# Ordering of the staged FFN weights against the gate sweep, PSUM placement of the bound and mismatch reductions, and extra waits on the Pool queue

A Trainium2 kernel in raw Bass, reviewed for correctness before it was run.

## The reference

~~~python
import numpy as np
import jax
import jax.numpy as jnp
def _softmax(x, axis=-1):
    return jax.nn.softmax(x, axis=axis)
def _gelu(x):
    return jax.nn.gelu(x, approximate=True)
def _silu(x):
    return jax.nn.silu(x)
def _sigmoid(x):
    return jax.nn.sigmoid(x)
def _layernorm(x, axis=-1, eps=1e-05):
    m = jnp.mean(x, axis=axis, keepdims=True)
    v = jnp.var(x, axis=axis, keepdims=True)
    return (x - m) / jnp.sqrt(v + eps)
def _scatter_add(tgt, idx, src, axis=0):
    return tgt.at[idx].add(src)
def _segment_sum(src, seg, n):
    return jax.ops.segment_sum(src, seg, n)
kernel_name = 'mk_seq_postln_d1_jaxref_r4_c9e7ab'
def setup_inputs(seed: int=0):
    np.random.seed(seed)
    _w = jnp.asarray
    def _L0_attn_setup():
        import jax, jax.numpy as jnp
        import numpy as np
        B, T, D_MODEL, D_STATE = (8, 512, 256, 64)
        key = jax.random.key(seed)
        ks = jax.random.split(key, 11)
        def lecun(k, shape):
            fan_in = shape[0]
            return jax.random.normal(k, shape, jnp.float32) / jnp.sqrt(jnp.float32(fan_in))
        return {'x': jax.random.normal(ks[0], (B, T, D_MODEL), jnp.float32), 'W_in': lecun(ks[1], (D_MODEL, D_STATE)), 'b_in': jnp.zeros((D_STATE,), jnp.float32), 'W_gate': lecun(ks[2], (D_MODEL, D_MODEL)), 'b_gate': jnp.zeros((D_MODEL,), jnp.float32), 'A': lecun(ks[3], (D_STATE, D_STATE)), 'Bm': lecun(ks[4], (D_STATE, D_STATE)), 'C': lecun(ks[5], (D_MODEL, D_STATE)), 'D': lecun(ks[6], (D_MODEL, D_STATE)), 'W_out': lecun(ks[7], (D_MODEL, D_MODEL)), 'b_out': jnp.zeros((D_MODEL,), jnp.float32)}
    _L0_attn_in = _L0_attn_setup()
    def _L0_ffn_setup():
        import jax, jax.numpy as jnp
        import numpy as np
        def _binarize(w):
            alpha = jax.lax.stop_gradient(jnp.mean(jnp.abs(w), axis=1, keepdims=True))
            bw = alpha * jnp.sign(w)
            return w + jax.lax.stop_gradient(bw - w)
        key = jax.random.key(seed)
        k1, k2, k3, k4, k5 = jax.random.split(key, 5)
        D, H = (256, 1024)
        x = jax.random.normal(k1, (64, 196, D), dtype=jnp.float32)
        w1 = jax.random.normal(k2, (H, D), dtype=jnp.float32) * 0.02
        b1 = jax.random.normal(k3, (H,), dtype=jnp.float32) * 0.02
        w2 = jax.random.normal(k4, (D, H), dtype=jnp.float32) * 0.02
        b2 = jax.random.normal(k5, (D,), dtype=jnp.float32) * 0.02
        return {'x': x, 'w1': w1, 'b1': b1, 'w2': w2, 'b2': b2}
    _L0_ffn_in = _L0_ffn_setup()
    _d = {'L0_attn_x': _L0_attn_in['x'], 'L0_attn_W_in': _L0_attn_in['W_in'], 'L0_attn_b_in': _L0_attn_in['b_in'], 'L0_attn_W_gate': _L0_attn_in['W_gate'], 'L0_attn_b_gate': _L0_attn_in['b_gate'], 'L0_attn_A': _L0_attn_in['A'], 'L0_attn_Bm': _L0_attn_in['Bm'], 'L0_attn_C': _L0_attn_in['C'], 'L0_attn_D': _L0_attn_in['D'], 'L0_attn_W_out': _L0_attn_in['W_out'], 'L0_attn_b_out': _L0_attn_in['b_out'], 'L0_ffn_w1': _L0_ffn_in['w1'], 'L0_ffn_b1': _L0_ffn_in['b1'], 'L0_ffn_w2': _L0_ffn_in['w2'], 'L0_ffn_b2': _L0_ffn_in['b2']}
    _x0 = _d['L0_attn_x']
    _d['L0_attn_x'] = jax.random.normal(jax.random.fold_in(jax.random.key(seed), 1), (2, 4096, 256), dtype=_x0.dtype)
    del _x0
    return _d
def reference(L0_attn_x, L0_attn_W_in, L0_attn_b_in, L0_attn_W_gate, L0_attn_b_gate, L0_attn_A, L0_attn_Bm, L0_attn_C, L0_attn_D, L0_attn_W_out, L0_attn_b_out, L0_ffn_w1, L0_ffn_b1, L0_ffn_w2, L0_ffn_b2):
    def _L0_attn_ref(x, W_in, b_in, W_gate, b_gate, A, Bm, C, D, W_out, b_out):
        import jax, jax.numpy as jnp
        import numpy as np
        B, T, D_MODEL, D_STATE = (8, 512, 256, 64)
        b, t, d_model = x.shape
        d_state = A.shape[0]
        u = x @ W_in + b_in
        g = jax.nn.sigmoid(x @ W_gate + b_gate)
        u_seq = jnp.swapaxes(u, 0, 1)
        g_seq = jnp.swapaxes(g, 0, 1)
        x_seq = jnp.swapaxes(x, 0, 1)
        def step(h_prev, inputs):
            u_t, g_t, x_t = inputs
            h_t = jnp.tanh(h_prev @ A + u_t @ Bm)
            y_t = h_t @ C.T + u_t @ D.T
            y_t = g_t * y_t + (1.0 - g_t) * x_t
            return (h_t, y_t)
        h0 = jnp.zeros((b, d_state), x.dtype)
        _, ys = jax.lax.scan(step, h0, xs=(u_seq, g_seq, x_seq))
        ys = jnp.swapaxes(ys, 0, 1)
        return ys @ W_out + b_out + x
    def _L0_ffn_ref(x, w1, b1, w2, b2):
        import jax, jax.numpy as jnp
        import numpy as np
        def _binarize(w):
            alpha = jax.lax.stop_gradient(jnp.mean(jnp.abs(w), axis=1, keepdims=True))
            bw = alpha * jnp.sign(w)
            return w + jax.lax.stop_gradient(bw - w)
        bw1 = _binarize(w1)
        h = jnp.einsum('bsd,hd->bsh', x, bw1) + b1
        h = jax.nn.gelu(h, approximate=False)
        bw2 = _binarize(w2)
        out = jnp.einsum('bsh,dh->bsd', h, bw2) + b2
        return out
    x = L0_attn_x
    x = _layernorm(x + _L0_attn_ref(x, L0_attn_W_in, L0_attn_b_in, L0_attn_W_gate, L0_attn_b_gate, L0_attn_A, L0_attn_Bm, L0_attn_C, L0_attn_D, L0_attn_W_out, L0_attn_b_out), axis=-1)
    x = _layernorm(x + _L0_ffn_ref(x, L0_ffn_w1, L0_ffn_b1, L0_ffn_w2, L0_ffn_b2), axis=-1)
    return x
_drawn_inputs = setup_inputs
def setup_inputs(seed=0):
    import zlib
    import numpy as np
    out = dict(_drawn_inputs(seed))
    spreads = {'L0_attn_b_in': (0.0, 0.52), 'L0_attn_b_gate': (0.0, 0.727), 'L0_attn_b_out': (0.0, 0.1)}
    factors = {'L0_ffn_b1': 8.0, 'L0_ffn_b2': 2.923}
    for name, (base, spread) in spreads.items():
        noise = np.random.default_rng([zlib.crc32(name.encode()), seed]).standard_normal(out[name].shape)
        drawn = base * np.exp(spread * noise) if base else spread * noise
        out[name] = jnp.asarray(drawn.astype(out[name].dtype))
    for name, factor in factors.items():
        out[name] = (out[name] * factor).astype(out[name].dtype)
    return out
~~~

## The kernel before

This version failed with a data race:

~~~text
RaceCondition: Single-core race (core 0)
WRITE(gT) without proper synchronization with prior op READ(gT) which is DVE instruction #101, but this WRITE is only synchronized with DVE instructions through #97.
Prior Instruction I-2270 : DVE TensorReduce out=[dt.float32@alpha2_set:[[2, 128], [1, 2]]] in=[dt.float32@gT_set+12288:[[16384, 128], [1024, 2], [1, 1024]]] op=AluOpType.add axis=AxisListType.X apply_absolute_value=True  update:S[prep_chain]++1
Current Instruction I-469 : ACT Activation out=[dt.float32@gT_set:R[Activation_tmp_467][[16384, 128], [1, 512]]] in=[dt.float32@bank0_set:[[512, 128], [1, 512]], dt.float32@b_gate_col_set:[[2, 128], [1, 1]], 1, 0] func=ActivationFunctionType.Sigmoid  update:S[gate_ready]++1
~~~

~~~python
from contextlib import ExitStack
import concourse.bass as bass
from concourse import mybir
F32 = mybir.dt.float32
F16 = mybir.dt.float16
I32 = mybir.dt.int32
ALU = mybir.AluOpType
ACT = mybir.ActivationFunctionType
AX = mybir.AxisListType
P = 128
STEPS = 4
RING = 5
LN_EPS = 1e-5
GUESS_TOLERANCE = 2.0 ** -18
X_SCALE = 1024.0
TOP = 2.0 ** 14
EXPONENT_BITS = 0x7F800000
def gated_rnn_ffn(nc, x, W_in, b_in, W_gate, b_gate, A, Bm, C, D, W_out, b_out, w1, b1, w2, b2, out):
    BATCH, T, DM = x.shape
    NS = A.shape[0]
    H = w1.shape[0]
    KD = DM // P
    HC = H // P
    CHUNKS = P // BATCH
    L = T // CHUNKS
    NB = L // STEPS
    N = STEPS * P
    assert NS == 64 and KD == 2 and L % STEPS == 0 and (NB - 1) % RING == 0 and N == 512 and HC == 8
    x_rows = x.rearrange("b (c s) d -> (b c) s d", s=L)
    out_rows = out.rearrange("b (c s) d -> (b c) s d", s=L)
    with ExitStack() as ctx:
        def sb(name, shape, dt=F32):
            return ctx.enter_context(nc.sbuf_tensor(name, shape, dt))
        def sem(name):
            return ctx.enter_context(nc.semaphore(name))
        xT = sb("xT", [P, NB, KD, N])
        gT = sb("gT", [P, NB, KD, N])
        hu = sb("hu", [P, L + 1, P])
        w_in = sb("w_in", [P, KD, P])
        w_gate = sb("w_gate", [P, KD, DM])
        w_out = sb("w_out", [P, KD, DM])
        w_rec = sb("w_rec", [P, NS])
        cd_t = sb("cd_t", [P, DM])
        w1s = sb("w1s", [P, KD, H], F16)
        w2s = sb("w2s", [P, HC, DM], F16)
        b_in_col = sb("b_in_col", [P, 1])
        b_gate_col = sb("b_gate_col", [P, KD])
        b1_col = sb("b1_col", [P, HC])
        alpha1 = sb("alpha1", [P, HC])
        alpha2 = sb("alpha2", [P, KD])
        alpha2_row = sb("alpha2_row", [P, DM])
        half_b_out = sb("half_b_out", [P, DM])
        b2_row = sb("b2_row", [P, DM])
        ident = sb("ident", [P, P])
        ident16 = sb("ident16", [P, P], F16)
        ones = sb("ones", [P, P])
        small = sb("small", [P, 32])
        neg_half = sb("neg_half", [P, STEPS])
        flag_i = sb("flag_i", [1, 1], I32)
        ysT = sb("ysT", [P, KD, N])
        x_load = sb("x_load", [P, STEPS, DM])
        x1_rows = sb("x1_rows", [P, STEPS, DM])
        hid = sb("hid", [P, 4, 2, N], F16)
        fin = sb("fin", [P, STEPS, DM])
        stats = sb("stats", [P, 2, STEPS, 6])
        moments = sb("moments", [P, 2, STEPS, 2])
        rstd = sb("rstd", [P, 2, STEPS])
        bank = [ctx.enter_context(nc.psum_tensor(f"bank{i}", [P, N], F32)) for i in range(8)]
        s_wa = sem("first_weights_in")
        s_wb = sem("gate_weights_in")
        s_wc = sem("late_weights_in")
        s_w12 = sem("ffn_weights_in")
        s_xin = [sem(f"x_block_in{i}") for i in range(RING)]
        s_const = sem("constants_ready")
        s_ident = sem("identity_steps")
        s_half = sem("exponent_ready")
        s_h0 = sem("initial_state_ready")
        s_xt = sem("x_transposed")
        s_xtr = sem("xT_ready")
        s_umm = sem("u_product")
        s_u = sem("u_ready")
        s_scan = sem("scan_product")
        s_h = sem("state_ready")
        s_guess = sem("guess_set")
        s_gmm = sem("gate_product")
        s_g = sem("gate_ready")
        s_gx = sem("gated_x_ready")
        s_cmp = sem("compare_steps")
        s_cnt = sem("mismatches_counted")
        s_flag = sem("flag_ready")
        s_rscan = sem("repair_product")
        s_rh = sem("repair_state")
        s_rguess = sem("repair_guess")
        s_done = sem("states_final")
        s_prep = sem("prep_chain")
        s_sgn = sem("signs_ready")
        s_cdp = sem("cd_transposed")
        s_cd = sem("cd_ready")
        s_wtp = sem("signs_transposed")
        s_wt = sem("sign_weights_ready")
        s_mt = sem("bound_transposed")
        s_m1 = sem("bound_reduced")
        s_mb = sem("bound_broadcast")
        s_a2p = sem("alpha2_broadcast")
        s_dg = sem("alpha2_diagonal")
        s_scale = sem("scales_ready")
        s_hb = sem("half_bias_ready")
        s_shift = sem("states_aligned")
        s_ymm = sem("y_product")
        s_t = sem("gated_y_ready")
        s_ys = sem("ys_ready")
        s_omm = sem("out_product")
        s_xl = sem("x_reloaded")
        s_xb = sem("x_plus_bias_ready")
        s_ln = sem("norm_chain")
        s_v1 = sem("first_variance_ready")
        s_rs1 = sem("first_rstd_ready")
        s_v2 = sem("second_variance_ready")
        s_rs2 = sem("second_rstd_ready")
        s_x1 = sem("x1_ready")
        s_x1t = sem("x1_transposed")
        s_xhi = sem("x1_hi_ready")
        s_xlo = sem("x1_lo_ready")
        s_x1b = sem("residual_ready")
        s_f1 = sem("hidden_product")
        s_gelu = sem("gelu_ready")
        s_hhi = sem("hidden_hi_ready")
        s_hlo = sem("hidden_lo_ready")
        s_f2 = sem("ffn_product")
        s_fin = sem("ffn_sum_ready")
        s_r2 = sem("ffn_residual_ready")
        s_or = sem("out_ready")
        s_st = sem("out_stored")
        def xrow_buf(slot):
            return gT[:, slot].rearrange("p k n -> p (k n)").rearrange("p (s d) -> p s d", d=DM)
        def rows_of(buf, n):
            return buf[:, n].rearrange("p k n -> p (k n)").rearrange("p (s d) -> p s d", d=DM)
        x1T = xT[:, :, :, :].rearrange("p b k n -> p b (k n)").bitcast(F16).rearrange(
            "p b (h s k r) -> p b h s k r", h=2, s=STEPS, k=KD)
        w1_stage = gT[:, NB - 2:NB].rearrange("p b k n -> p (b k n)").rearrange("p (j d) -> p j d", d=DM)
        w2_stage = gT[:, NB - 4:NB - 2].rearrange("p b k n -> p (b k n)").rearrange("p (k h) -> p k h", k=KD)
        w1_sgn = hid[:, 0:2].rearrange("p a b n -> p (a b n)").rearrange("p (j d) -> p j d", d=DM)
        w2_sgn = hid[:, 2:4].rearrange("p a b n -> p (a b n)").rearrange("p (k h) -> p k h", k=KD)
        neg_w1 = ysT[:, :, :].rearrange("p k n -> p (k n)").bitcast(F16).rearrange("p (j d) -> p j d", d=DM)
        neg_w2 = fin[:, :, :].rearrange("p a b -> p (a b)").bitcast(F16).rearrange("p (k h) -> p k h", k=KD)
        cd_stage = x1_rows[:, 0:1, :].rearrange("p a (k n) -> p (a k) n", k=KD)
        diag = x1_rows[:, 1:2, :].rearrange("p a (k n) -> p (a k) n", k=KD)
        end_state = hu[0:NS, L, :].rearrange("p (b c) -> p b c", b=BATCH)[:, :, 0:CHUNKS - 1]
        guess = hu[0:NS, 0, :].rearrange("p (b c) -> p b c", b=BATCH)[:, :, 1:CHUNKS]
        gap = x_load[0:NS, 0, 0:P - BATCH].rearrange("p (b c) -> p b c", b=BATCH)
        gap_max = small[0:NS, 0:1]
        gap_flag = small[0:NS, 1:2]
        bound = small[:, 2:2 + HC]
        bound_max = small[:, 10:11]
        bound_all = small[0:1, 11:12]
        inv_scale = small[:, 12:13]
        hid_scale = small[:, 13:14]
        bound_pow = small[:, 14:15]
        abs_b1 = small[:, 16:16 + HC]
        block = ctx.enter_context(nc.Block())
        @block.sync
        def _(sp):
            for j in range(RING):
                sp.dma_start(xrow_buf(j), x_rows[:, j * STEPS:(j + 1) * STEPS, :]).then_inc(s_xin[j], 16)
            with sp.Fori(0, (NB - 1) // RING - 1) as i:
                for q in range(RING):
                    sp.wait_ge(s_xt, i * (RING * STEPS) + (q + 1) * STEPS)
                    sp.dma_start(xrow_buf(q), x_rows[:, bass.ds(i * (RING * STEPS) + (RING + q) * STEPS, STEPS), :]
                                 ).then_inc(s_xin[q], 16)
            sp.wait_ge(s_xt, (NB - RING) * STEPS)
            sp.dma_start(xrow_buf(0), x_rows[:, L - STEPS:L, :]).then_inc(s_xin[0], 16)
            sp.wait_ge(s_xt, L - 2 * STEPS)
            sp.dma_start(w1_stage, w1.rearrange("(p j) d -> p j d", j=HC)).then_inc(s_w12, 16)
            sp.dma_start(w2_stage, w2.rearrange("(k p) h -> p k h", p=P)).then_inc(s_w12, 16)
            sp.wait_ge(s_done, 1)
            sp.dma_start(x_load[:, :, :], x_rows[:, 0:STEPS, :]).then_inc(s_xl, 16)
            sp.wait_ge(s_xb, 1)
            sp.dma_start(x_load[:, :, :], x_rows[:, STEPS:2 * STEPS, :]).then_inc(s_xl, 16)
            with sp.Fori(0, NB - 2) as i:
                sp.wait_ge(s_xb, i + 2)
                sp.dma_start(x_load[:, :, :], x_rows[:, bass.ds((i + 2) * STEPS, STEPS), :]).then_inc(s_xl, 16)
                sp.wait_ge(s_or, i + 1)
                sp.dma_start(out_rows[:, bass.ds(i * STEPS, STEPS), :], rows_of(gT, i)).then_inc(s_st, 16)
            for n in range(NB - 2, NB):
                sp.wait_ge(s_or, n + 1)
                sp.dma_start(out_rows[:, n * STEPS:(n + 1) * STEPS, :], rows_of(gT, n)).then_inc(s_st, 16)
            sp.wait_ge(s_st, 16 * NB)
        @block.gpsimd
        def _(pool):
            pool.memset(ident[:, :], 0.0).then_inc(s_ident, 1)
            pool.memset(hu[0:NS, 0, :], 0.0).then_inc(s_h0, 1)
            pool.memset(w_in[:, :, 0:NS], 0.0).then_inc(s_h0, 1)
            pool.memset(ones[:, :], 1.0).then_inc(s_const, 1)
            pool.memset(neg_half[:, :], -0.5).then_inc(s_half, 1)
            pool.wait_ge(s_ident, 1)
            pool.affine_select(out=ident[:, :], in_=ident[:, :], compare_op=ALU.not_equal, fill=1.0, base=0,
                               pattern=[[-1, P]], channel_multiplier=1).then_inc(s_const, 1)
            pool.wait_ge(s_const, 2)
            pool.tensor_copy(ident16[:, :], ident[:, :]).then_inc(s_const, 1)
            pool.dma_start(cd_stage[:, :, 0:NS], C.rearrange("(k p) s -> p k s", p=P)).then_inc(s_wc, 16)
            pool.dma_start(cd_stage[:, :, NS:2 * NS], D.rearrange("(k p) s -> p k s", p=P)).then_inc(s_wc, 16)
            pool.dma_start(w_out[:, :, :], W_out.rearrange("(k p) m -> p k m", p=P)).then_inc(s_wc, 16)
            pool.dma_start(b1_col[:, :], b1.rearrange("(p j) -> p j", j=HC)).then_inc(s_wc, 16)
            pool.dma_start(half_b_out[:, :], b_out.partition_broadcast(P)).then_inc(s_wc, 16)
            pool.dma_start(b2_row[:, :], b2.partition_broadcast(P)).then_inc(s_wc, 16)
            def align(n):
                for s in range(STEPS):
                    done = pool.tensor_copy(hu[0:NS, bass.ds(n * STEPS + s, 1), :],
                                            hu[0:NS, bass.ds(n * STEPS + s + 1, 1), :])
                done.then_inc(s_shift, 1)
            def mix(n, first=False):
                for m in range(KD):
                    if m == 0 and not first:
                        pool.wait_ge(s_omm, n * 2)
                    pool.wait_ge(s_t, n * KD + m + 1)
                    pool.tensor_tensor(ysT[:, m, :], gT[:, n, m, :], xT[:, n, m, :], ALU.subtract).then_inc(s_ys, 1)
            def add_bias(n):
                pool.wait_ge(s_xl, n * 16 + 16)
                pool.tensor_tensor(x1_rows[:, :, :], x_load[:, :, :],
                                   half_b_out[:, None, :].broadcast_to([P, STEPS, DM]), ALU.add).then_inc(s_xb, 1)
            def residual(n):
                pool.wait_ge(s_x1, n * 2 + 2)
                pool.tensor_tensor(rows_of(gT, n), x1_rows[:, :, :],
                                   b2_row[:, None, :].broadcast_to([P, STEPS, DM]), ALU.add).then_inc(s_x1b, 1)
            def second_sum(n):
                pool.wait_ge(s_fin, n * STEPS + STEPS)
                pool.wait_ge(s_x1b, n + 1)
                pool.tensor_tensor(rows_of(gT, n), fin[:, :, :], rows_of(gT, n), ALU.add).then_inc(s_r2, 1)
            def first_rstd(n, pair):
                pool.wait_ge(s_v1, n * 2 + pair + 1)
                pool.tensor_tensor(rstd[:, 0, 2 * pair:2 * pair + 2], rstd[:, 0, 2 * pair:2 * pair + 2],
                                   neg_half[:, 0:2], ALU.pow).then_inc(s_rs1, 1)
            def second_rstd(n):
                pool.wait_ge(s_v2, n + 1)
                pool.tensor_tensor(rstd[:, 1, :], rstd[:, 1, :], neg_half[:, :], ALU.pow).then_inc(s_rs2, 1)
            def iteration(n, stage_a, final, last_a=False):
                if final:
                    second_sum(n - 1)
                if stage_a:
                    mix(n + 1)
                if final:
                    second_rstd(n - 1)
                if stage_a:
                    for pair in range(2):
                        first_rstd(n + 1, pair)
                    if not last_a:
                        align(n + 2)
                    residual(n + 1)
                    if not last_a:
                        pool.wait_ge(s_x1t, n * 2 + 4)
                        pool.wait_ge(s_x1b, n + 2)
                        add_bias(n + 2)
            pool.wait_ge(s_half, 1)
            pool.wait_ge(s_done, 1)
            align(0)
            pool.wait_ge(s_hb, 1)
            add_bias(0)
            mix(0, first=True)
            for pair in range(2):
                first_rstd(0, pair)
            align(1)
            residual(0)
            pool.wait_ge(s_x1t, 2)
            pool.wait_ge(s_x1b, 1)
            add_bias(1)
            iteration(0, True, False)
            with pool.Fori(1, NB - 2) as i:
                iteration(i, True, True)
            iteration(NB - 2, True, True, last_a=True)
            iteration(NB - 1, False, True)
            second_sum(NB - 1)
            second_rstd(NB - 1)
        @block.scalar
        def _(act):
            act.dma_start(w_in[:, :, NS:P], W_in.rearrange("(k p) s -> p k s", p=P)).then_inc(s_wa, 16)
            act.dma_start(w_rec[0:NS, :], A).then_inc(s_wa, 16)
            act.dma_start(w_rec[NS:P, :], Bm).then_inc(s_wa, 16)
            act.dma_start(b_in_col[NS:P, :], b_in.rearrange("(s a) -> s a", a=1)).then_inc(s_wa, 16)
            act.dma_start(w_gate[:, :, :], W_gate.rearrange("(k p) m -> p k m", p=P)).then_inc(s_wb, 16)
            act.dma_start(b_gate_col[:, :], b_gate.rearrange("(k p) -> p k", p=P),
                          allow_slow_non_contiguous=True).then_inc(s_wb, 16)
            with act.Fori(0, NB) as j:
                for s in range(STEPS):
                    act.wait_ge(s_scan, j * STEPS + s + 1)
                    nc.scalar.activation(hu[0:NS, bass.ds(j * STEPS + s + 1, 1), :],
                                         bank[6 + s % 2][0:NS, None, 0:P], ACT.Tanh).then_inc(s_h, 1)
            with act.Fori(0, NB) as j:
                for s in range(STEPS):
                    act.wait_ge(s_scan, j * STEPS + L + s + 1)
                    nc.scalar.activation(hu[0:NS, bass.ds(j * STEPS + s + 1, 1), :],
                                         bank[6 + s % 2][0:NS, None, 0:P], ACT.Tanh).then_inc(s_h, 1)
                    if s % 2:
                        m = s // 2
                        if m == 0:
                            act.wait_ge(s_wb, 32)
                        act.wait_ge(s_gmm, j * KD + m + 1)
                        nc.scalar.activation(gT[:, j, m, :], bank[m][:, :], ACT.Sigmoid,
                                             bias=b_gate_col[:, m:m + 1]).then_inc(s_g, 1)
            for w in range(4):
                act.wait_ge(s_wtp, w + 1)
                src = bank[w][:, :].bitcast(F16)
                if w < 2:
                    nc.scalar.activation(w1s[:, w, :], src, ACT.Copy).then_inc(s_wt, 1)
                else:
                    nc.scalar.activation(w2s[:, (w - 2) * 4:(w - 1) * 4, :].rearrange("p j d -> p (j d)"), src,
                                         ACT.Copy).then_inc(s_wt, 1)
            act.wait_ge(s_wc, 96)
            nc.scalar.mul(half_b_out[:, :], half_b_out[:, :], 0.5).then_inc(s_hb, 1)
            act.wait_ge(s_flag, 1)
            differ = act.value_load(flag_i[0:1, 0:1], min_val=0, max_val=NS)
            with act.If(differ):
                with act.Fori(0, CHUNKS) as r:
                    with act.Fori(0, L // 2) as j:
                        for s in range(2):
                            act.wait_ge(s_rscan, r * L + j * 2 + s + 1)
                            nc.scalar.activation(hu[0:NS, bass.ds(j * 2 + s + 1, 1), :],
                                                 bank[6 + s][0:NS, None, 0:P], ACT.Tanh).then_inc(s_rh, 1)
            def x1_hi(n, pair):
                act.wait_ge(s_x1t, n * 2 + pair + 1)
                nc.scalar.activation(
                    x1T[:, n, 0, 2 * pair:2 * pair + 2].rearrange("p s k r -> p (s k r)"),
                    bank[6 + pair][:, :], ACT.Copy, scale=X_SCALE).then_inc(s_xhi, 1)
            def iteration(n, stage_a, first=False):
                for c in range(HC):
                    b = bank[4 + c % 2]
                    act.wait_ge(s_f1, n * HC + c + 1)
                    nc.scalar.activation(b[:, :], b[:, :], ACT.Gelu, bias=b1_col[:, c:c + 1],
                                         scale=alpha1[:, c:c + 1]).then_inc(s_gelu, 1)
                    act.wait_ge(s_gelu, n * HC + c + 1)
                    if not (first and c < 4):
                        act.wait_ge(s_f2, n * HC + c - 3)
                    nc.scalar.activation(hid[:, c % 4, 0, :], b[:, :], ACT.Copy,
                                         scale=hid_scale[:, 0:1]).then_inc(s_hhi, 1)
                    if stage_a and c >= HC - 2:
                        x1_hi(n + 1, c - (HC - 2))
            act.wait_ge(s_scale, 1)
            x1_hi(0, 0)
            x1_hi(0, 1)
            iteration(0, True, first=True)
            with act.Fori(1, NB - 1) as i:
                iteration(i, True)
            iteration(NB - 1, False)
        @block.tensor
        def _(pe):
            def transpose_step(j, s, slot, wait_bank):
                if wait_bank:
                    pe.wait_ge(s_xtr, j * STEPS - STEPS + s + 1)
                for k in range(KD):
                    done = nc.tensor.transpose(bank[s][:, k * P:(k + 1) * P],
                                               xrow_buf(slot)[:, s, k * P:(k + 1) * P], ident[:, :])
                done.then_inc(s_xt, 1)
            def u_half(j, half, wait_bank):
                pe.wait_ge(s_xtr, j * STEPS + 2 * half + 2)
                if wait_bank:
                    pe.wait_ge(s_u, j * 2 - 2 + half + 1)
                for k in range(KD):
                    done = nc.tensor.matmul(bank[4 + half][:, 0:N // 2], w_in[:, k, :],
                                            xT[:, j, k, half * (N // 2):(half + 1) * (N // 2)],
                                            start=(k == 0), stop=(k == KD - 1))
                done.then_inc(s_umm, 1)
            def scan_step(t, parity, done_sem):
                nc.tensor.matmul(bank[6 + parity][0:NS, 0:P], w_rec[:, :], hu[:, t, :],
                                 start=True, stop=True).then_inc(done_sem, 1)
            pe.wait_ge(s_const, 3)
            pe.wait_ge(s_xin[0], 16)
            for s in range(STEPS):
                transpose_step(0, s, 0, False)
            pe.wait_ge(s_wa, 64)
            pe.wait_ge(s_h0, 2)
            for half in range(2):
                u_half(0, half, False)
            def sweep0_block(j, slot, arrived, first):
                for s in range(STEPS):
                    t = j * STEPS + s
                    pe.wait_ge(s_u, j * 2 + s // 2 + 1)
                    if not (first and s == 0):
                        pe.wait_ge(s_h, t)
                    scan_step(t, s % 2, s_scan)
                    if slot is not None:
                        if s == 0:
                            pe.wait_ge(s_xin[slot], arrived)
                        if s < 2:
                            transpose_step(j + 1, 2 * s, slot, True)
                            transpose_step(j + 1, 2 * s + 1, slot, True)
                        else:
                            u_half(j + 1, s - 2, True)
            for q in range(RING):
                sweep0_block(q, (q + 1) % RING, 16 * ((q + 1) // RING + 1), q == 0)
            with pe.Fori(1, (NB - 1) // RING) as i:
                for q in range(RING):
                    sweep0_block(i * RING + q, (q + 1) % RING, i * 16 + 16 * ((q + 1) // RING + 1), False)
            sweep0_block(NB - 1, None, 0, False)
            pe.wait_ge(s_wb, 32)
            pe.wait_ge(s_guess, 1)
            def sweep1_block(j, first):
                for s in range(STEPS):
                    pe.wait_ge(s_h, j * STEPS + L + s)
                    scan_step(j * STEPS + s, s % 2, s_scan)
                    m, k = divmod(s, 2)
                    if k == 0 and not first:
                        pe.wait_ge(s_g, j * KD - KD + m + 1)
                    done = nc.tensor.matmul(bank[m][:, :], w_gate[:, k, m * P:(m + 1) * P], xT[:, j, k, :],
                                            start=(k == 0), stop=(k == KD - 1))
                    if k == KD - 1:
                        done.then_inc(s_gmm, 1)
            sweep1_block(0, True)
            with pe.Fori(1, NB) as j:
                sweep1_block(j, False)
            pe.wait_ge(s_wc, 96)
            for k in range(KD):
                done = nc.tensor.transpose(bank[4][:, k * P:(k + 1) * P], cd_stage[:, k, :], ident[:, :])
            done.then_inc(s_cdp, 1)
            pe.wait_ge(s_sgn, 2)
            pe.wait_ge(s_g, NB * KD)
            for k in range(KD):
                for j in range(HC):
                    done = nc.tensor.transpose(bank[k][:, :].bitcast(F16)[:, j * P:(j + 1) * P],
                                               w1_sgn[:, j, k * P:(k + 1) * P], ident16[:, :])
                done.then_inc(s_wtp, 1)
            for j in range(HC):
                for k in range(KD):
                    at = (j % 4) * DM + k * P
                    done = nc.tensor.transpose(bank[2 + j // 4][:, :].bitcast(F16)[:, at:at + P],
                                               w2_sgn[:, k, :].rearrange("p (q j) -> p q j", j=HC)[:, :, j],
                                               ident16[:, :])
                if j % 4 == 3:
                    done.then_inc(s_wtp, 1)
            pe.wait_ge(s_dg, 2)
            for k in range(KD):
                done = nc.tensor.matmul(bank[5][:, k * P:(k + 1) * P], ones[:, :], diag[:, k, :], start=True, stop=True)
            done.then_inc(s_a2p, 1)
            pe.wait_ge(s_prep, 4)
            nc.tensor.transpose(bank[4][0:1, 3 * P:4 * P], bound_max, ident[:, :]).then_inc(s_mt, 1)
            pe.wait_ge(s_m1, 1)
            nc.tensor.matmul(bank[4][:, 2 * P:2 * P + 1], ones[0:1, :], bound_all, start=True, stop=True).then_inc(s_mb, 1)
            pe.wait_ge(s_cmp, 3)
            nc.tensor.matmul(bank[6][0:1, 2 * P:2 * P + 1], gap_flag, ones[0:NS, 0:1], start=True, stop=True).then_inc(s_cnt, 1)
            pe.wait_ge(s_flag, 1)
            differ = pe.value_load(flag_i[0:1, 0:1], min_val=0, max_val=NS)
            with pe.If(differ):
                with pe.Fori(0, CHUNKS) as r:
                    with pe.Fori(0, L // 2) as j:
                        for s in range(2):
                            pe.wait_ge(s_rguess, r + 1)
                            pe.wait_ge(s_rh, r * L + j * 2 + s)
                            scan_step(j * 2 + s, s, s_rscan)
            def y_products(n, first=False):
                pe.wait_ge(s_shift, n + 1)
                if not first:
                    pe.wait_ge(s_xlo, n * 2)
                for m in range(KD):
                    nc.tensor.matmul(bank[6 + m][:, :], cd_t[:, m * P:(m + 1) * P],
                                     hu[:, bass.ds(n * STEPS, STEPS), :].rearrange("p s r -> p (s r)"),
                                     start=True, stop=True).then_inc(s_ymm, 1)
            def out_products(n, pair):
                if pair == 0:
                    pe.wait_ge(s_ys, n * KD + KD)
                for e in range(2):
                    tile = 2 * pair + e
                    for k in range(KD):
                        done = nc.tensor.matmul(bank[6 + pair][:, e * DM:(e + 1) * DM],
                                                ysT[:, k, tile * P:(tile + 1) * P], w_out[:, k, :],
                                                start=(k == 0), stop=(k == KD - 1))
                done.then_inc(s_omm, 1)
            def x1_transposes(n, pair):
                pe.wait_ge(s_x1, n * 2 + pair + 1)
                for e in range(2):
                    for k in range(KD):
                        at = (e * KD + k) * P
                        done = nc.tensor.transpose(bank[6 + pair][:, at:at + P],
                                                   x1_rows[:, 2 * pair + e, k * P:(k + 1) * P], ident[:, :])
                done.then_inc(s_x1t, 1)
            def hidden(n, c, first=False):
                if c == 0:
                    pe.wait_ge(s_xlo, n * 2 + 2)
                if not (first and c < 2):
                    pe.wait_ge(s_hlo, n * HC + c - 1)
                for k in range(KD):
                    for part in range(2):
                        done = nc.tensor.matmul(bank[4 + c % 2][:, :], w1s[:, k, c * P:(c + 1) * P],
                                                x1T[:, n, part, :, k, :],
                                                start=(k == 0 and part == 0), stop=(k == KD - 1 and part == 1))
                done.then_inc(s_f1, 1)
            def ffn_out(n, c, first=False):
                pe.wait_ge(s_hlo, n * HC + c + 1)
                if c == 0 and not first:
                    pe.wait_ge(s_fin, n * STEPS)
                for tile in range(STEPS):
                    for part in range(2):
                        done = nc.tensor.matmul(bank[tile][:, 0:DM], hid[:, c % 4, part, tile * P:(tile + 1) * P],
                                                w2s[:, c, :], start=(c == 0 and part == 0),
                                                stop=(c == HC - 1 and part == 1))
                done.then_inc(s_f2, 1)
            def iteration(n, stage_a, first=False):
                for c in range(HC):
                    if stage_a and c in (3, 4):
                        out_products(n + 1, c - 3)
                    if stage_a and c in (6, 7):
                        x1_transposes(n + 1, c - 6)
                    hidden(n, c, first)
                    if stage_a and c == 0:
                        y_products(n + 1)
                    if c >= 2:
                        ffn_out(n, c - 2, first)
                ffn_out(n, HC - 2)
                ffn_out(n, HC - 1)
            pe.wait_ge(s_cd, 1)
            y_products(0, first=True)
            for pair in range(2):
                out_products(0, pair)
            for pair in range(2):
                x1_transposes(0, pair)
            pe.wait_ge(s_wt, 4)
            pe.wait_ge(s_scale, 1)
            iteration(0, True, first=True)
            with pe.Fori(1, NB - 1) as i:
                iteration(i, True)
            iteration(NB - 1, False)
        @block.vector
        def _(dve):
            def x_out(j, s):
                dve.wait_ge(s_xt, j * STEPS + s + 1)
                nc.vector.tensor_copy(xT[:, j, :, s * P:(s + 1) * P],
                                      bank[s][:, 0:DM].rearrange("p (k r) -> p k r", k=KD)).then_inc(s_xtr, 1)
            def u_out(j, half):
                dve.wait_ge(s_umm, j * 2 + half + 1)
                nc.vector.tensor_scalar(
                    hu[NS:P, bass.ds(j * STEPS + half * 2, 2), :],
                    bank[4 + half][NS:P, 0:N // 2].rearrange("p (s r) -> p s r", r=P),
                    b_in_col[NS:P, :], None, ALU.add).then_inc(s_u, 1)
            dve.wait_ge(s_wa, 64)
            with dve.Fori(0, NB) as j:
                for s in range(STEPS):
                    x_out(j, s)
                for half in range(2):
                    u_out(j, half)
            dve.wait_ge(s_h, L)
            nc.vector.tensor_copy(guess, end_state).then_inc(s_guess, 1)
            dve.wait_ge(s_w12, 32)
            nc.vector.tensor_scalar(neg_w1, w1_stage, 0.0, None, ALU.is_lt)
            nc.vector.tensor_scalar(neg_w2, w2_stage, 0.0, None, ALU.is_lt)
            nc.vector.tensor_reduce(alpha1[:, :], w1_stage, AX.X, ALU.add, apply_absolute_value=True)
            nc.vector.tensor_reduce(alpha2[:, :], w2_stage, AX.X, ALU.add, apply_absolute_value=True).then_inc(s_prep, 1)
            dve.wait_ge(s_prep, 1)
            nc.vector.scalar_tensor_tensor(out=w1_sgn, in0=w1_stage, scalar=0.0, in1=neg_w1, op0=ALU.is_gt,
                                           op1=ALU.subtract).then_inc(s_sgn, 1)
            nc.vector.scalar_tensor_tensor(out=w2_sgn, in0=w2_stage, scalar=0.0, in1=neg_w2, op0=ALU.is_gt,
                                           op1=ALU.subtract).then_inc(s_sgn, 1)
            dve.wait_ge(s_const, 3)
            dve.wait_ge(s_wc, 96)
            for k in range(KD):
                nc.vector.tensor_scalar(diag[:, k, :], ident[:, :], alpha2[:, k:k + 1], 1.0 / H, ALU.mult,
                                        ALU.mult).then_inc(s_dg, 1)
            nc.vector.scalar_tensor_tensor(out=abs_b1, in0=b1_col[:, :], scalar=-1.0, in1=b1_col[:, :], op0=ALU.mult,
                                           op1=ALU.max).then_inc(s_prep, 1)
            dve.wait_ge(s_prep, 2)
            nc.vector.tensor_tensor(bound, alpha1[:, :], abs_b1, ALU.add).then_inc(s_prep, 1)
            dve.wait_ge(s_prep, 3)
            nc.vector.tensor_reduce(bound_max, bound, AX.X, ALU.max).then_inc(s_prep, 1)
            nc.vector.tensor_scalar(alpha1[:, :], alpha1[:, :], 1.0 / (DM * X_SCALE), None, ALU.mult).then_inc(s_prep, 1)
            with dve.Fori(0, NB) as j:
                dve.wait_ge(s_g, j * KD + KD)
                nc.vector.scalar_tensor_tensor(
                    out=xT[:, j].rearrange("p k n -> p (k n)"), in0=gT[:, j].rearrange("p k n -> p (k n)"),
                    scalar=-1.0, in1=xT[:, j].rearrange("p k n -> p (k n)"), op0=ALU.add,
                    op1=ALU.mult).then_inc(s_gx, 1)
            dve.wait_ge(s_h, 2 * L)
            nc.vector.tensor_tensor(gap, end_state, guess, ALU.subtract).then_inc(s_cmp, 1)
            dve.wait_ge(s_cmp, 1)
            nc.vector.tensor_reduce(gap_max, gap, AX.XY, ALU.max, apply_absolute_value=True).then_inc(s_cmp, 1)
            dve.wait_ge(s_cmp, 2)
            nc.vector.tensor_scalar(gap_flag, gap_max, GUESS_TOLERANCE, None, ALU.is_gt).then_inc(s_cmp, 1)
            dve.wait_ge(s_cdp, 1)
            nc.vector.tensor_copy(cd_t[:, :], bank[4][:, 0:DM]).then_inc(s_cd, 1)
            dve.wait_ge(s_mt, 1)
            nc.vector.tensor_reduce(bound_all, bank[4][0:1, 3 * P:4 * P], AX.X, ALU.max).then_inc(s_m1, 1)
            dve.wait_ge(s_mb, 1)
            nc.vector.tensor_scalar(bound_pow, bank[4][:, 2 * P:2 * P + 1], 2.0 ** -100, None, ALU.max).then_inc(s_prep, 1)
            dve.wait_ge(s_prep, 6)
            nc.vector.tensor_single_scalar(bound_pow.bitcast(I32), bound_pow.bitcast(I32), EXPONENT_BITS,
                                           ALU.bitwise_and).then_inc(s_prep, 1)
            dve.wait_ge(s_prep, 7)
            nc.vector.tensor_scalar(inv_scale, bound_pow, 1.0 / TOP, None, ALU.mult).then_inc(s_prep, 1)
            dve.wait_ge(s_prep, 8)
            nc.vector.reciprocal(hid_scale, inv_scale).then_inc(s_prep, 1)
            dve.wait_ge(s_a2p, 1)
            nc.vector.tensor_scalar(alpha2_row[:, :], bank[5][:, 0:DM], inv_scale, None, ALU.mult).then_inc(s_prep, 1)
            dve.wait_ge(s_prep, 10)
            dve.wait_ge(s_cnt, 1)
            nc.vector.tensor_copy(flag_i[:, :], bank[6][0:1, 2 * P:2 * P + 1]).then_inc(s_flag, 1)
            dve.wait_ge(s_flag, 1)
            differ = dve.value_load(flag_i[0:1, 0:1], min_val=0, max_val=NS)
            with dve.If(differ):
                with dve.Fori(0, CHUNKS) as r:
                    dve.wait_ge(s_rh, r * L)
                    nc.vector.tensor_copy(guess, end_state).then_inc(s_rguess, 1)
                dve.wait_ge(s_rh, CHUNKS * L)
            dve.wait_ge(s_gx, NB)
            nc.vector.tensor_copy(small[:, 31:32], inv_scale).then_inc(s_done, 1)
            nc.vector.tensor_copy(small[:, 30:31], inv_scale).then_inc(s_scale, 1)
            def gate_y(n, m):
                dve.wait_ge(s_ymm, n * KD + m + 1)
                nc.vector.tensor_tensor(gT[:, n, m, :], bank[6 + m][:, :], gT[:, n, m, :], ALU.mult).then_inc(s_t, 1)
            def row_stats(which, rows, tiles, at, done_sem):
                for t in tiles:
                    done = nc.vector.bn_stats(stats[:, which, t, :], rows[:, t, :])
                done.then_inc(s_ln, 1)
                dve.wait_ge(s_ln, at + 1)
                nc.vector.memset(small[:, 29:30], 0.0)
                for t in tiles:
                    done = nc.vector.bn_aggr(moments[:, which, t, :], stats[:, which, t, :])
                done.then_inc(s_ln, 1)
                dve.wait_ge(s_ln, at + 2)
                lo, hi = tiles[0], tiles[-1] + 1
                nc.vector.tensor_scalar(rstd[:, which, lo:hi], moments[:, which, lo:hi, 1], LN_EPS, None,
                                        ALU.add).then_inc(done_sem, 1)
            def normalise(which, rows, tiles, done_sem):
                for t in tiles:
                    done = nc.vector.tensor_scalar(rows[:, t, :], rows[:, t, :], moments[:, which, t, 0:1],
                                                   rstd[:, which, t:t + 1], ALU.subtract, ALU.mult)
                done.then_inc(done_sem, 1)
            FIRST = 3
            SECOND = 2
            PER = 2 * FIRST + SECOND
            def first_stats(n, pair, at):
                dve.wait_ge(s_omm, n * 2 + pair + 1)
                dve.wait_ge(s_xb, n + 1)
                for e in range(2):
                    t = 2 * pair + e
                    done = nc.vector.scalar_tensor_tensor(out=x1_rows[:, t, :], in0=x1_rows[:, t, :], scalar=2.0,
                                                          in1=bank[6 + pair][:, e * DM:(e + 1) * DM], op0=ALU.mult,
                                                          op1=ALU.add)
                done.then_inc(s_ln, 1)
                dve.wait_ge(s_ln, at + 1)
                row_stats(0, x1_rows, (2 * pair, 2 * pair + 1), at + 1, s_v1)
            def first_norm(n, pair):
                dve.wait_ge(s_rs1, n * 2 + pair + 1)
                normalise(0, x1_rows, (2 * pair, 2 * pair + 1), s_x1)
            def second_stats(n, at):
                dve.wait_ge(s_r2, n + 1)
                row_stats(1, rows_of(gT, n), range(STEPS), at, s_v2)
            def second_norm(n):
                dve.wait_ge(s_rs2, n + 1)
                normalise(1, rows_of(gT, n), range(STEPS), s_or)
            def x1_lo(n, pair):
                dve.wait_ge(s_xhi, n * 2 + pair + 1)
                nc.vector.scalar_tensor_tensor(
                    out=x1T[:, n, 1, 2 * pair:2 * pair + 2].rearrange("p s k r -> p (s k r)"),
                    in0=bank[6 + pair][:, :], scalar=X_SCALE,
                    in1=x1T[:, n, 0, 2 * pair:2 * pair + 2].rearrange("p s k r -> p (s k r)"),
                    op0=ALU.mult, op1=ALU.subtract).then_inc(s_xlo, 1)
            def hidden_lo(n, c):
                dve.wait_ge(s_hhi, n * HC + c + 1)
                nc.vector.scalar_tensor_tensor(out=hid[:, c % 4, 1, :], in0=bank[4 + c % 2][:, :],
                                               scalar=hid_scale[:, 0:1], in1=hid[:, c % 4, 0, :], op0=ALU.mult,
                                               op1=ALU.subtract).then_inc(s_hlo, 1)
            def ffn_scale(n):
                dve.wait_ge(s_f2, n * HC + HC)
                for t in range(STEPS):
                    nc.vector.tensor_tensor(fin[:, t, :], bank[t][:, 0:DM], alpha2_row[:, :], ALU.mult).then_inc(s_fin, 1)
            def iteration(n, stage_a, final, at):
                if final:
                    ffn_scale(n - 1)
                if stage_a:
                    for m in range(KD):
                        gate_y(n + 1, m)
                for c in range(HC):
                    hidden_lo(n, c)
                    if final and c == 1:
                        second_stats(n - 1, at)
                        at = at + SECOND
                    if stage_a and c in (2, 3):
                        first_stats(n + 1, c - 2, at)
                        at = at + FIRST
                    if final and c == 3:
                        second_norm(n - 1)
                    if stage_a and c in (4, 5):
                        first_norm(n + 1, c - 4)
                    if stage_a and c >= HC - 2:
                        x1_lo(n + 1, c - (HC - 2))
            for m in range(KD):
                gate_y(0, m)
            first_stats(0, 0, 0)
            first_stats(0, 1, FIRST)
            first_norm(0, 0)
            first_norm(0, 1)
            x1_lo(0, 0)
            x1_lo(0, 1)
            iteration(0, True, False, 2 * FIRST)
            with dve.Fori(1, NB - 1) as i:
                iteration(i, True, True, i * PER + (4 * FIRST - PER))
            at = 4 * FIRST + (NB - 2) * PER
            iteration(NB - 1, False, True, at)
            ffn_scale(NB - 1)
            second_stats(NB - 1, at + SECOND)
            second_norm(NB - 1)
_INS = ['L0_attn_x', 'L0_attn_W_in', 'L0_attn_b_in', 'L0_attn_W_gate', 'L0_attn_b_gate', 'L0_attn_A', 'L0_attn_Bm',
        'L0_attn_C', 'L0_attn_D', 'L0_attn_W_out', 'L0_attn_b_out', 'L0_ffn_w1', 'L0_ffn_b1', 'L0_ffn_w2', 'L0_ffn_b2']
def kernel(**inputs):
    import numpy as _np
    import concourse.bacc as _bacc
    from concourse import mybir as _mybir
    from concourse.bass_utils import run_bass_kernel_spmd as _run
    nc = _bacc.Bacc("TRN2", target_bir_lowering=False, num_devices=1)
    arrays, args = {}, []
    for name in _INS:
        a = _np.ascontiguousarray(inputs[name])
        arrays[f"in_{name}"] = a
        args.append(nc.dram_tensor(f"in_{name}", a.shape, _mybir.dt.from_np(a.dtype), kind="ExternalInput").ap())
    shape = arrays["in_L0_attn_x"].shape
    args.append(nc.dram_tensor("out_rows", shape, _mybir.dt.float32, kind="ExternalOutput").ap())
    gated_rnn_ffn(nc, *args)
    r = _run(nc, [arrays], core_ids=[0])
    return r.results[0]["out_rows"]
~~~

## The change

The kernel keeps raw w1 and w2 in the last four blocks of `gT` until their signs and row sums are taken, so the gate sweep on the Activation engine is split and pauses before those blocks until both sign tensors exist. The bound reduction moves from bank 4 to bank 7 and the mismatch count stays in bank 6 but moves to column 0, both after the last tanh has read those banks. The Pool state shift now counts and waits per copy, and a constant wait is placed between Pool operations.

~~~diff
--- before.py
+++ after.py
@@ -136,10 +136,11 @@
         def rows_of(buf, n):
             return buf[:, n].rearrange("p k n -> p (k n)").rearrange("p (s d) -> p s d", d=DM)
         x1T = xT[:, :, :, :].rearrange("p b k n -> p b (k n)").bitcast(F16).rearrange(
             "p b (h s k r) -> p b h s k r", h=2, s=STEPS, k=KD)
+        STAGED = 4
         w1_stage = gT[:, NB - 2:NB].rearrange("p b k n -> p (b k n)").rearrange("p (j d) -> p j d", d=DM)
-        w2_stage = gT[:, NB - 4:NB - 2].rearrange("p b k n -> p (b k n)").rearrange("p (k h) -> p k h", k=KD)
+        w2_stage = gT[:, NB - STAGED:NB - 2].rearrange("p b k n -> p (b k n)").rearrange("p (k h) -> p k h", k=KD)
         w1_sgn = hid[:, 0:2].rearrange("p a b n -> p (a b n)").rearrange("p (j d) -> p j d", d=DM)
         w2_sgn = hid[:, 2:4].rearrange("p a b n -> p (a b n)").rearrange("p (k h) -> p k h", k=KD)
         neg_w1 = ysT[:, :, :].rearrange("p k n -> p (k n)").bitcast(F16).rearrange("p (j d) -> p j d", d=DM)
         neg_w2 = fin[:, :, :].rearrange("p a b -> p (a b)").bitcast(F16).rearrange("p (k h) -> p k h", k=KD)
@@ -156,8 +157,10 @@
         inv_scale = small[:, 12:13]
         hid_scale = small[:, 13:14]
         bound_pow = small[:, 14:15]
         abs_b1 = small[:, 16:16 + HC]
+        def apart(eng):
+            eng.wait_ge(s_const, 3)
         block = ctx.enter_context(nc.Block())
         @block.sync
         def _(sp):
             for j in range(RING):
@@ -202,36 +205,44 @@
             pool.dma_start(w_out[:, :, :], W_out.rearrange("(k p) m -> p k m", p=P)).then_inc(s_wc, 16)
             pool.dma_start(b1_col[:, :], b1.rearrange("(p j) -> p j", j=HC)).then_inc(s_wc, 16)
             pool.dma_start(half_b_out[:, :], b_out.partition_broadcast(P)).then_inc(s_wc, 16)
             pool.dma_start(b2_row[:, :], b2.partition_broadcast(P)).then_inc(s_wc, 16)
-            def align(n):
+            def align(n, first=False):
                 for s in range(STEPS):
-                    done = pool.tensor_copy(hu[0:NS, bass.ds(n * STEPS + s, 1), :],
-                                            hu[0:NS, bass.ds(n * STEPS + s + 1, 1), :])
-                done.then_inc(s_shift, 1)
+                    if not (first and s == 0):
+                        apart(pool)
+                        pool.wait_ge(s_shift, n * STEPS + s)
+                    pool.tensor_copy(hu[0:NS, bass.ds(n * STEPS + s, 1), :],
+                                     hu[0:NS, bass.ds(n * STEPS + s + 1, 1), :]).then_inc(s_shift, 1)
             def mix(n, first=False):
                 for m in range(KD):
                     if m == 0 and not first:
+                        apart(pool)
                         pool.wait_ge(s_omm, n * 2)
                     pool.wait_ge(s_t, n * KD + m + 1)
                     pool.tensor_tensor(ysT[:, m, :], gT[:, n, m, :], xT[:, n, m, :], ALU.subtract).then_inc(s_ys, 1)
             def add_bias(n):
+                apart(pool)
                 pool.wait_ge(s_xl, n * 16 + 16)
                 pool.tensor_tensor(x1_rows[:, :, :], x_load[:, :, :],
                                    half_b_out[:, None, :].broadcast_to([P, STEPS, DM]), ALU.add).then_inc(s_xb, 1)
             def residual(n):
+                apart(pool)
                 pool.wait_ge(s_x1, n * 2 + 2)
                 pool.tensor_tensor(rows_of(gT, n), x1_rows[:, :, :],
                                    b2_row[:, None, :].broadcast_to([P, STEPS, DM]), ALU.add).then_inc(s_x1b, 1)
             def second_sum(n):
+                apart(pool)
                 pool.wait_ge(s_fin, n * STEPS + STEPS)
                 pool.wait_ge(s_x1b, n + 1)
                 pool.tensor_tensor(rows_of(gT, n), fin[:, :, :], rows_of(gT, n), ALU.add).then_inc(s_r2, 1)
             def first_rstd(n, pair):
+                apart(pool)
                 pool.wait_ge(s_v1, n * 2 + pair + 1)
                 pool.tensor_tensor(rstd[:, 0, 2 * pair:2 * pair + 2], rstd[:, 0, 2 * pair:2 * pair + 2],
                                    neg_half[:, 0:2], ALU.pow).then_inc(s_rs1, 1)
             def second_rstd(n):
+                apart(pool)
                 pool.wait_ge(s_v2, n + 1)
                 pool.tensor_tensor(rstd[:, 1, :], rstd[:, 1, :], neg_half[:, :], ALU.pow).then_inc(s_rs2, 1)
             def iteration(n, stage_a, final, last_a=False):
                 if final:
@@ -251,9 +262,9 @@
                         pool.wait_ge(s_x1b, n + 2)
                         add_bias(n + 2)
             pool.wait_ge(s_half, 1)
             pool.wait_ge(s_done, 1)
-            align(0)
+            align(0, first=True)
             pool.wait_ge(s_hb, 1)
             add_bias(0)
             mix(0, first=True)
             for pair in range(2):
@@ -283,20 +294,24 @@
                 for s in range(STEPS):
                     act.wait_ge(s_scan, j * STEPS + s + 1)
                     nc.scalar.activation(hu[0:NS, bass.ds(j * STEPS + s + 1, 1), :],
                                          bank[6 + s % 2][0:NS, None, 0:P], ACT.Tanh).then_inc(s_h, 1)
-            with act.Fori(0, NB) as j:
+            def sweep1_block(j):
                 for s in range(STEPS):
                     act.wait_ge(s_scan, j * STEPS + L + s + 1)
                     nc.scalar.activation(hu[0:NS, bass.ds(j * STEPS + s + 1, 1), :],
                                          bank[6 + s % 2][0:NS, None, 0:P], ACT.Tanh).then_inc(s_h, 1)
                     if s % 2:
                         m = s // 2
-                        if m == 0:
-                            act.wait_ge(s_wb, 32)
                         act.wait_ge(s_gmm, j * KD + m + 1)
                         nc.scalar.activation(gT[:, j, m, :], bank[m][:, :], ACT.Sigmoid,
                                              bias=b_gate_col[:, m:m + 1]).then_inc(s_g, 1)
+            act.wait_ge(s_wb, 32)
+            with act.Fori(0, NB - STAGED) as j:
+                sweep1_block(j)
+            act.wait_ge(s_sgn, 2)
+            with act.Fori(NB - STAGED, NB) as j:
+                sweep1_block(j)
             for w in range(4):
                 act.wait_ge(s_wtp, w + 1)
                 src = bank[w][:, :].bitcast(F16)
                 if w < 2:
@@ -428,14 +443,15 @@
             pe.wait_ge(s_dg, 2)
             for k in range(KD):
                 done = nc.tensor.matmul(bank[5][:, k * P:(k + 1) * P], ones[:, :], diag[:, k, :], start=True, stop=True)
             done.then_inc(s_a2p, 1)
+            pe.wait_ge(s_h, 2 * L)
             pe.wait_ge(s_prep, 4)
-            nc.tensor.transpose(bank[4][0:1, 3 * P:4 * P], bound_max, ident[:, :]).then_inc(s_mt, 1)
+            nc.tensor.transpose(bank[7][0:1, 0:P], bound_max, ident[:, :]).then_inc(s_mt, 1)
             pe.wait_ge(s_m1, 1)
-            nc.tensor.matmul(bank[4][:, 2 * P:2 * P + 1], ones[0:1, :], bound_all, start=True, stop=True).then_inc(s_mb, 1)
+            nc.tensor.matmul(bank[7][:, 0:1], ones[0:1, :], bound_all, start=True, stop=True).then_inc(s_mb, 1)
             pe.wait_ge(s_cmp, 3)
-            nc.tensor.matmul(bank[6][0:1, 2 * P:2 * P + 1], gap_flag, ones[0:NS, 0:1], start=True, stop=True).then_inc(s_cnt, 1)
+            nc.tensor.matmul(bank[6][0:1, 0:1], gap_flag, ones[0:NS, 0:1], start=True, stop=True).then_inc(s_cnt, 1)
             pe.wait_ge(s_flag, 1)
             differ = pe.value_load(flag_i[0:1, 0:1], min_val=0, max_val=NS)
             with pe.If(differ):
                 with pe.Fori(0, CHUNKS) as r:
@@ -444,9 +460,9 @@
                             pe.wait_ge(s_rguess, r + 1)
                             pe.wait_ge(s_rh, r * L + j * 2 + s)
                             scan_step(j * 2 + s, s, s_rscan)
             def y_products(n, first=False):
-                pe.wait_ge(s_shift, n + 1)
+                pe.wait_ge(s_shift, n * STEPS + STEPS)
                 if not first:
                     pe.wait_ge(s_xlo, n * 2)
                 for m in range(KD):
                     nc.tensor.matmul(bank[6 + m][:, :], cd_t[:, m * P:(m + 1) * P],
@@ -572,11 +588,11 @@
             nc.vector.tensor_scalar(gap_flag, gap_max, GUESS_TOLERANCE, None, ALU.is_gt).then_inc(s_cmp, 1)
             dve.wait_ge(s_cdp, 1)
             nc.vector.tensor_copy(cd_t[:, :], bank[4][:, 0:DM]).then_inc(s_cd, 1)
             dve.wait_ge(s_mt, 1)
-            nc.vector.tensor_reduce(bound_all, bank[4][0:1, 3 * P:4 * P], AX.X, ALU.max).then_inc(s_m1, 1)
+            nc.vector.tensor_reduce(bound_all, bank[7][0:1, 0:P], AX.X, ALU.max).then_inc(s_m1, 1)
             dve.wait_ge(s_mb, 1)
-            nc.vector.tensor_scalar(bound_pow, bank[4][:, 2 * P:2 * P + 1], 2.0 ** -100, None, ALU.max).then_inc(s_prep, 1)
+            nc.vector.tensor_scalar(bound_pow, bank[7][:, 0:1], 2.0 ** -100, None, ALU.max).then_inc(s_prep, 1)
             dve.wait_ge(s_prep, 6)
             nc.vector.tensor_single_scalar(bound_pow.bitcast(I32), bound_pow.bitcast(I32), EXPONENT_BITS,
                                            ALU.bitwise_and).then_inc(s_prep, 1)
             dve.wait_ge(s_prep, 7)
@@ -586,9 +602,9 @@
             dve.wait_ge(s_a2p, 1)
             nc.vector.tensor_scalar(alpha2_row[:, :], bank[5][:, 0:DM], inv_scale, None, ALU.mult).then_inc(s_prep, 1)
             dve.wait_ge(s_prep, 10)
             dve.wait_ge(s_cnt, 1)
-            nc.vector.tensor_copy(flag_i[:, :], bank[6][0:1, 2 * P:2 * P + 1]).then_inc(s_flag, 1)
+            nc.vector.tensor_copy(flag_i[:, :], bank[6][0:1, 0:1]).then_inc(s_flag, 1)
             dve.wait_ge(s_flag, 1)
             differ = dve.value_load(flag_i[0:1, 0:1], min_val=0, max_val=NS)
             with dve.If(differ):
                 with dve.Fori(0, CHUNKS) as r:
~~~

## The check

The check is the build for the chip, then a run in the instruction-level simulator with its race detector on. The run must end, and the outputs must be finite and agree with the reference within bounds. The ways it can end:

A. it passes
B. a data race: two accesses to the same memory (SBUF, PSUM or DRAM) that nothing orders, a PSUM bank conflict among them
C. a semaphore race: a wait that different increments can meet, or an increment or clear that is not ordered with a wait and can change what the wait sees
D. deadlock or hang: instructions wait on each other for ever, whether the build finds the cycle, the simulator stops, or the run times out
E. NaN or inf turns up in an output or on the way
F. wrong values: finite, but they differ from the reference by more than the check allows
G. a read of memory that was never written or still holds another tile's data, or an access out of bounds
H. the build refuses the kernel: no space, an operand or instruction that the hardware rules do not allow, or a check of the builder such as low-precision accumulation
I. the chip stops the program with an error

## The review, before the run

Sizes used: L=64, NB=16, CHUNKS=64, STEPS=4, HC=8.

**Staged weights in `gT` (reported race).**
- `w2_stage` is blocks 12–13 and `w1_stage` is blocks 14–15. ACT now runs blocks 0–11, then `act.wait_ge(s_sgn, 2)`, then 12–15.
- Both sign instructions are the last DVE readers of the stages. They follow `dve.wait_ge(s_prep, 1)`, which comes from the alpha2 reduction, so all six readers are covered.
- The stage DMAs are covered through `s_w12`.
- No cycle: DVE reaches `s_sgn` after `s_guess` and `s_w12`, without needing `s_g`. SP needs `s_xt` 56 of 64, which sweep 0 supplies.
- Ring slots 0–4 do not touch blocks 12–15. PE's reads of them reach ACT through `s_gmm`.
- The hoisted `s_wb` wait depends on DMAs that ACT itself queued earlier.

**Banks 4, 6 and 7.**
- The bound used to share bank 4 with the `cd_t` copy. It now uses bank 7 after `pe.wait_ge(s_h, 2 * L)`, that is 128, the last tanh.
- The transpose, `s_mt`, DVE max, `s_m1`, matmul, `s_mb` chain alternates PE and DVE on the bank, so there is no overlap. The Trainium skill's PSUM page makes any two engines on one bank and quadrant a collision.
- The count in bank 6 follows `s_cmp` 3 and is read before `s_flag`. Repair scans wait on `s_flag`. `y_products(0)` waits on `s_shift` 4, which follows `s_done`.
- `s_prep` runs 1 to 10; the waits at 1, 2, 3, 4, 6, 7, 8 and 10 match.

**Pool.**
- Copy s+1 of `align` overwrites the column that copy s reads. Each copy now increments `s_shift` and the next waits for `n * STEPS + s`. PE waits for `n * STEPS + STEPS`. Totals agree at 64.
- `apart` waits for `s_const` 3. Pool supplies all three increments before this phase, so it cannot block.

**Second phase, which the earlier run did not reach. This deserves the least trust.**
- `x1_rows`: `add_bias(n+2)` waits for `s_x1t` 2n+4 and `s_x1b` n+2; DVE's use is covered by `s_x1` inside `residual`.
- `ysT`: `mix(n)` waits for `s_omm` 2n, and PE waits for `s_ys` 2n+2.
- `fin`: `ffn_scale(n)` overwrites it only after DVE has waited for `s_r2` n for the previous block.
- `hid` slots: ACT waits for `s_f2` n*8+c-3, exactly chunk c-4 finished. DVE follows `s_hhi`.
- Banks 4/5: PE waits for `s_hlo` n*8+c-1, which is chunk c-2. Banks 0–3: `s_fin` n*4. Banks 6/7: y waits for `s_xlo`, out for `s_ys`, transposes for `s_x1`.
- `s_ln`: setup uses 6 and iteration 0 brings it to 12. The loop base i*8+4 gives 12 at i=1, and the tail starts at 124, then 126. All agree.
- `x_load`: SP issues block i+2 after `s_xb` i+2, up to block 15. The `s_or` wait before the next load is met in DVE's iteration at c=3, before that load is needed.
- The per-iteration order of Pool, DVE, PE and ACT was followed from `second_sum` to `add_bias`; no cycle was found.

**Layouts and numerics.**
- Hidden unit p*8+j is consistent across w1, b1, alpha1 and the strided w2 transpose. State shift, C/D stacking and `x_rows` agree with the reference.
- |x1|*1024 is at most 16384 and the scaled hidden stays below 2^15, so fp16 does not overflow.
- Guess error shrinks by roughly 0.6 a step, so 64 steps leave it far below 2^-18. Repair should be skipped and is exact otherwise.
- Every column of the banks that are read has been written, and `hu[NS:P, L]` is never read.
- Storage is about 204 KiB per partition, unchanged. The Trainium skill's SBUF page gives about 208 KiB usable.

The remaining doubt is an unseen hazard in the long second phase.

Chances: A 0.80, B 0.08, C 0.02, D 0.03, E 0.01, F 0.03, G 0.01, H 0.02, I 0.00.

Forecast: A

## The result

The version passed the check.

## Why

**Staged weights in `gT`.** Block n of `gT` starts at float 1024·n. The old message's `gT_set+12288` is therefore block 12, the start of `w2_stage`.

The message can be counted out. The first DVE loop issues six instructions a trip over 16 trips, which makes 96. The guess copy is #97, the two `is_lt` instructions are #98 and #99, the alpha1 reduction is #100, and the alpha2 reduction is #101, as printed.

So ACT's sigmoid was ordered only after the guess copy. That order came through `pe.wait_ge(s_guess, 1)` and `s_gmm`. Nothing made the sigmoid wait for the readers of the staged weights.

Now ACT runs blocks 0 to 11, then `act.wait_ge(s_sgn, 2)`, then `act.Fori(NB - STAGED, NB)`, which is blocks 12 to 15. The two sign instructions are the last readers of the stages. They follow `dve.wait_ge(s_prep, 1)`, which covers the reductions and the comparisons ahead of it on DVE. The old race is gone in this run.

Waiting for 1 would cover the w1 signs only and leave the w2 sign read of blocks 12 and 13 open. Splitting at `NB - 2` would leave the same two blocks open.

**No cycle from the new wait.** DVE reaches the sign instructions after `s_guess` and `s_w12`, and neither needs a gate. DVE's first wait on `s_g` comes later. Had the gated-x loop stood before the sign instructions, DVE would wait for all 16 blocks while ACT held back the last four.

**Bank 7.** The bound's transpose and broadcast now follow `pe.wait_ge(s_h, 2 * L)`, which is 128, the last tanh of the two sweeps to read banks 6 and 7. From there PE and DVE alternate through `s_mt`, `s_m1` and `s_mb`.

In the old placement, PE's bound transpose into bank 4 needed only `s_prep` 4. DVE's `cd_t` copy from bank 4 comes later on DVE, so the two could overlap in one bank. The old run stopped at the `gT` race, so that overlap is not run.

The new `s_h` wait spells out an order that PE already had. `pe.wait_ge(s_g, NB * KD)` stands earlier in PE's program, and ACT makes its last `s_g` increment after its last sweep tanh.

**Bank 6.** The mismatch count waits for `s_cmp` 3, which DVE reaches after `dve.wait_ge(s_h, 2 * L)`. DVE reads the count before `s_flag`. The repair scans wait for `s_flag`, and the first `y_products` waits for copies that follow `s_done`.

**State shift.** Copy s+1 overwrites the column that copy s reads. Each copy now increments `s_shift`, and the next waits for `n * STEPS + s`. `align` is called for blocks 0 to 15, so the total is 64, and PE waits for `n * STEPS + STEPS`, at most 64. Leaving PE's old `n + 1` would have let block 0's products start after one copy of four.

**The constant waits.** `apart` waits for `s_const` 3, which Pool itself has supplied earlier. It cannot block, and it orders nothing beyond Pool's own constant setup.

**Not settled.** The one run without the bank moves, the `s_shift` chain and the `apart` waits stopped at the `gT` race, so the need for each is not shown. A pass does not say whether the repair branch was taken, nor how near the outputs came to the bound.

## On a chip

Not run on a chip: real engine timing and the accuracy of the Tanh, Sigmoid and Gelu tables remain open. The Trainium skill's "ScalarE: Activation LUTs" page says these functions are table fits with per-function error budgets; nothing shown tells whether the simulator reproduces those fits or how much margin the output had.

## The review in hindsight

The forecast was right. The deciding step was to name both sign instructions as the last DVE readers of the stages, to tie the earlier readers to them through `s_prep`, and then to check that DVE reaches `s_sgn` without needing `s_g`. Together those close the reported race and rule out the deadlock that such a wait can bring.

The bank walk was also sound: it noticed that the bound had shared bank 4 with the `cd_t` copy and found the `s_h` wait that puts bank 7's new use after the last sweep tanh. It did not note that PE's earlier wait for all of `s_g` already gives that order.

There are two small weaknesses. "Guess error shrinks by roughly 0.6 a step" rests on no line and no run, and the pass does not show whether repair was skipped. The better support was in the sentence after it, that repair "is exact otherwise": the repair branch recomputes the states. The review also says `apart` cannot block, but not that it adds no order between the data accesses of the second phase, so the safety of the Pool work has to rest on the other waits.

## What to carry to other kernels

When scratch data is staged inside a buffer that a later sweep fills, list every reader of the stage and the transfer that fills it, check that the wait that gates the sweep comes after all of them on whatever engine they run, and check that the gated trips cover all the staged blocks. Then check that the reader can reach that increment without anything the sweep produces after its pause. In a race message, count the engine's instructions up to the two numbers it gives: that shows which instruction the writer was last ordered after on that engine and which readers it missed. When an increment moves from once per group to once per copy, recompute every wait on that semaphore.
